# A change to a kernel

A Trainium2 kernel in raw Bass. Each change is traced through the code before it is run; then its result is given, and at the end why.

## The inputs

From the reference program:

~~~python
kernel_name = 'mk_macaron_d1_jaxref_r4_d4a4eb'
~~~

The reference program's inputs, by name, type and shape:

~~~text
L0_attn_x: float32 [2, 2048, 256]
L0_attn_norm_w: float32 [256]
L0_attn_W_in: float32 [1024, 256]
L0_attn_conv_w: float32 [512, 1, 4]
L0_attn_conv_b: float32 [512]
L0_attn_W_dt: float32 [512, 512]
L0_attn_b_dt: float32 [512]
L0_attn_W_B: float32 [16, 512]
L0_attn_W_C: float32 [16, 512]
L0_attn_A_log: float32 [512, 16]
L0_attn_D_param: float32 [512]
L0_attn_W_out: float32 [256, 512]
L0_attn_residual_scale: float32 []
L0_ffn_w1: float32 [1024, 256]
L0_ffn_b1: float32 [1024]
L0_ffn_w2: float32 [256, 1024]
L0_ffn_b2: float32 [256]
~~~

## The kernel

This version passes the check below. Parts that the changes do not touch are left out, as marked.

~~~python
from contextlib import ExitStack
import concourse.bass as bass
from concourse import mybir
F32 = mybir.dt.float32
ALU = mybir.AluOpType
ACT = mybir.ActivationFunctionType
P = 128
B, L, D = 2, 2048, 256
E = 512
N = 16
H = 1024
TAPS = 4
KD, KE, KH = D // P, E // P, H // P
TT = 256
TILES = L // TT
G = B * TT // P
# ... lines 17 to 19 left out
ROWS = KE * B * N
CB = 12
CT = CB * S
BLOCKS = -(-L // S)
PAIRS_BODY = 12
BODY = 2 * CB
TURNS = BLOCKS // BODY
TAIL = -(-(BLOCKS - TURNS * BODY) // 2) * 2
CHUNKS = 2 * TURNS + -(-TAIL // CB)
LP = (CHUNKS * CB + 1) * S + 8
HALF = CT // 2
DT_MID, DT_HALF = (0.1 + 0.001) / 2, (0.1 - 0.001) / 2
# ... lines 32 to 40 stand in the diff
    def sync(self):
        self.eng.wait_ge(self.sem, self.base + self.n)
    def done(self):
        assert self.n == self.per, (self.n, self.per)
def hold(eng, settled, sem, value):
    if not isinstance(value, int):
        value = eng.to_reg(value)
        eng.wait_ge(*settled)
    eng.wait_ge(sem, value)
class FfnWeights:
    def __init__(self, nc, ctx, dram, tag):
        def sb(name, shape):
            return ctx.enter_context(nc.sbuf_tensor(f"{tag}_{name}", shape, F32))
        def sem(name):
            return ctx.enter_context(nc.semaphore(f"{tag}_{name}"))
        self.dram = dram
        self.s1 = sb("s1", [P, KD, H])
# ... lines 58 to 65 left out
        self.loaded = sem("w_loaded")
# ... lines 67 to 73 left out
    def load(self, sp, w1n):
        d = self.dram
        sp.dma_start(w1n[:], d["w1"].rearrange("(m p) k -> p m k", p=P)).then_inc(self.loaded, 16)
        sp.dma_start(self.s1[:], d["w1T"].rearrange("(k p) h -> p k h", p=P)).then_inc(self.loaded, 16)
        sp.dma_start(self.s2[:], d["w2T"].rearrange("(k p) d -> p k d", p=P)).then_inc(self.loaded, 16)
        sp.dma_start(self.b1[:], d["b1"]).then_inc(self.loaded, 16)
        sp.dma_start(self.b2[:], d["b2"].broadcast_to([P, D])).then_inc(self.loaded, 16)
    def on_act(self, act, w1n, w2abs):
        act.wait_ge(self.loaded, 80)
# ... lines 83 to 89 left out
    def on_pool(self, pool):
# ... lines 91 to 94 left out
        pool.affine_select(out=self.ident[:], in_=self.ident[:], compare_op=ALU.not_equal, fill=1.0,
                           base=0, pattern=[[-1, P]], channel_multiplier=1).then_inc(self.consts, 1)
# ... lines 97 to 102 left out
    def on_dve(self, dve, psum):
        dve.wait_ge(self.abs1, KH)
        dve.wait_ge(self.loaded, 80)
# ... lines 106 to 110 left out
class RowNorm:
# ... lines 112 to 120 left out
    def stats(self, dve, ch, src, i):
        for g in range(G):
            ch.add(dve.bn_stats(self.st[:, g, :], src[:, g, :]))
        hold(dve, (self.consts, 1), ch.sem, ch.base + ch.n)
# ... lines 125 to 136 left out
class Ffn:
    DVE_STEPS = 2 * G + 1
    def __init__(self, nc, ctx, tag, w, psT, psM, psO):
        def sb(name, shape):
            return ctx.enter_context(nc.sbuf_tensor(f"{tag}_{name}", shape, F32))
        def sem(name):
            return ctx.enter_context(nc.semaphore(f"{tag}_{name}"))
        self.w, self.psT, self.psM, self.psO = w, psT, psM, psO
        self.xn = sb("xn", [P, G, D])
        self.xb = sb("xb", [P, G, D])
        self.xT = sb("xT", [P, KD, COLS])
        self.g = sb("g", [P, KH, COLS])
        self.norm = RowNorm(nc, ctx, f"{tag}_ln", 1e-5, w.mhalf[:], w.consts)
        self.chain = sem("dve_chain")
        self.xn_ready = sem("xn_ready")
        self.xb_ready = sem("xb_ready")
        self.turned = sem("turned")
        self.xT_ready = sem("xT_ready")
        self.up_done = sem("up_done")
        self.gelu_done = sem("gelu_done")
# ... lines 157 to 172 stand in the diff
                                  self.w.ident[:])
# ... lines 174 to 180 stand in the diff
        for m in range(KH):
            if m >= 2:
                pe.wait_ge(self.gelu_done, i * KH + m - 1)
            for k in range(KD):
                mm = pe.matmul(self.psM[:, m % 2, :], self.w.s1[:, k, m * P:(m + 1) * P], self.xT[:, k, :],
                               start=(k == 0), stop=(k == KD - 1))
            mm.then_inc(self.up_done, 1)
    def act_up(self, act, i):
# ... lines 189 to 211 stand in the diff
        def sb(name, shape):
            return ctx.enter_context(nc.sbuf_tensor(name, shape, F32))
        def sem(name):
            return ctx.enter_context(nc.semaphore(name))
        psT = ctx.enter_context(nc.psum_tensor("p_psT", [P, KD, COLS], F32))
        psM = ctx.enter_context(nc.psum_tensor("p_psM", [P, 2, COLS], F32))
        psB = ctx.enter_context(nc.psum_tensor("p_psB", [P, 2, COLS], F32))
        psO = ctx.enter_context(nc.psum_tensor("p_psO", [P, G, D], F32))
        w = FfnWeights(nc, ctx, dram, "fa")
        ffn = Ffn(nc, ctx, "fa", w, psT, psM, psO)
        ln2 = RowNorm(nc, ctx, "ln2", 1e-5, w.mhalf[:], w.consts)
        win = sb("win", [P, KD, 2 * E])
# ... lines 224 to 228 left out
        normw = sb("normw", [P, KD])
# ... lines 230 to 239 left out
        zT = sb("zT", [P, KD, COLS])
# ... lines 241 to 262 left out
        z_turned = sem("z_turned")
        zT_ready = sem("zT_ready")
        proj_done = sem("proj_done")
        proj_read = sem("proj_read")
        conv_done = sem("conv_done")
        halo_done = sem("halo_done")
        xc_ready = sem("xc_ready")
        act_chain = sem("act_chain")
        dve_chain = sem("p_dve_chain")
        sp_ready = sem("sp_ready")
        th_ready = sem("th_ready")
        l_ready = sem("l_ready")
        dt_ready = sem("dt_ready")
# ... lines 276 to 281 stand in the diff
        def steps(i):
            return bass.ds(i * TT, TT)
        with nc.Block() as block:
            @block.sync
            def _(sp):
                w.load(sp, w1n)
                for dst, src in ((win[:], dram["winT"].rearrange("(k p) m -> p k m", p=P)),
                                 (wdt[:], dram["wdtT"].rearrange("(k p) m -> p k m", p=P)),
                                 (wbc[:], dram["wbcT"].rearrange("(k p) m -> p k m", p=P)),
                                 (convw[:], dram["convw"]), (convb[:], dram["convb"]),
                                 (bdt[:], dram["bdt"]), (normw[:], dram["normw"])):
                    sp.dma_start(dst, src).then_inc(p_loaded, 16)
                sp.wait_ge(pad_zero, 1)
                n = LP - L
                zero = pad[:].rearrange("p a c -> p (a c)")[:, 0:KE * B * n].rearrange("p (a c) -> p a c", c=n)
                sp.dma_start(dram["dt"][:, :, L:LP], zero).then_inc(padded, 16)
# ... lines 298 to 305 stand in the diff
                                     ).then_inc(x_in, 16)
                    hold(sp, (w.loaded, 80), r_ready, i + 1)
                    for b in range(B):
                        sp.dma_start(dram["r"][b, steps(i), :].rearrange("(h p) d -> p h d", p=P),
                                     r[:, 2 * b:2 * b + 2, :]).then_inc(r_out, 16)
# ... lines 311 to 326 stand in the diff
                    hold(sp, (w.loaded, 80), s, n * TILES)
            @block.gpsimd
            def _(pool):
                w.on_pool(pool)
                with pool.Fori(0, TILES) as i:
                    ffn.norm.on_pool(pool, i)
                    ln2.on_pool(pool, i)
                    pool.wait_ge(ms_ready, i + 1)
                    pool.tensor_tensor(rr[:], v2[:], w.mhalf[:], ALU.pow).then_inc(rms_ready, 1)
            @block.tensor
            def _(pe):
                w.on_pe(pe, w2abs, psO[:, 0, :])
                pe.wait_ge(w.signs, 2)
# ... lines 340 to 346 stand in the diff
                    pe.wait_ge(zn_ready, i * G + G)
                    for k in range(KD):
                        for g in range(G):
# ... lines 350 to 370 stand in the diff
                    mm.then_inc(proj_done, 1)
            @block.scalar
            def _(act):
                w.on_act(act, w1n, w2abs)
                act.wait_ge(w.ready, 3)
                act.wait_ge(p_loaded, 16 * 7)
                act.wait_ge(bias_set, 1)
                with act.Fori(0, TILES) as i:
                    ch = Chain(act, act_chain, ACT_B, i)
# ... lines 380 to 390 stand in the diff
                            act.activation(xbuf[:, m, :, TAPS - 1:], psB[:, m % 2, :].rearrange("p (b t) -> p b t", b=B),
                                           ACT.Copy).then_inc(proj_read, 1)
# ... lines 393 to 410 stand in the diff
                    ch.sync()
                    act.activation(e[:], e[:], ACT.Ln, bias=w.ones[:, 0:1]).then_inc(l_ready, 1)
                    act.wait_ge(sp_ready, i + 1)
                    act.activation(e[:], v[:], ACT.Tanh, scale=SHARP / (DT_HALF + 1e-8),
                                   bias=dtbias[:]).then_inc(th_ready, 1)
                    ch.done()
            @block.vector
            def _(dve):
                dve.memset(pad[:], 0.0).then_inc(pad_zero, 1)
                dve.memset(xbuf[:, :, :, 0:TAPS - 1], 0.0).then_inc(halo_done, 1)
                dve.memset(dtbias[:], -DT_MID * SHARP / (DT_HALF + 1e-8)).then_inc(bias_set, 1)
                w.on_dve(dve, psO[:, 0, :])
                dve.wait_ge(p_loaded, 16 * 7)
                dve.wait_ge(padded, 48)
                with dve.Fori(0, TILES) as i:
                    ch = Chain(dve, dve_chain, DVE_B, i)
                    dve.wait_ge(x_in, i * 32 + 32)
                    ffn.dve_in(dve, xt, i)
                    ffn.dve_out(dve, x1, i)
                    dve.wait_ge(ffn.dst_ready, i + 1)
                    ln2.stats(dve, ch, x1, i)
                    ln2.apply(dve, x1, z, i, z_ready)
                    dve.wait_ge(z_ready, i * G + G)
                    for g in range(G):
                        ch.add(dve.tensor_tensor_reduce(out=sq[:, g, :], in0=z[:, g, :], in1=z[:, g, :], scale=1.0,
                                                        scalar=0.0, op0=ALU.mult, op1=ALU.add,
# ... lines 437 to 451 stand in the diff
                            src = xbuf[:, c, :, tap:tap + TT]
                            if tap == 0:
                                ins = dve.tensor_scalar(out, src, convw[:, c, 0:1], convb[:, c:c + 1],
                                                        ALU.mult, ALU.add)
                            else:
                                ins = dve.scalar_tensor_tensor(out=out, in0=src, scalar=convw[:, c, tap:tap + 1],
                                                               in1=out, op0=ALU.mult, op1=ALU.add)
                            if tap == TAPS - 1:
                                ins.then_inc(conv_done, 1)
                            else:
                                ch.add(ins)
                        if tap < TAPS - 1:
                            ch.sync()
                    dve.wait_ge(conv_done, i * KE + KE)
                    ch.add(dve.tensor_copy(sq[:, 0, 0:KE * B * (TAPS - 1)].rearrange("p (c b t) -> p c b t", c=KE, b=B),
                                           xbuf[:, :, :, TT:]))
                    ch.sync()
                    dve.tensor_copy(xbuf[:, :, :, 0:TAPS - 1],
                                    sq[:, 0, 0:KE * B * (TAPS - 1)].rearrange("p (c b t) -> p c b t", c=KE, b=B)
                                    ).then_inc(halo_done, 1)
                    dve.wait_ge(halo_done, i + 2)
                    dve.wait_ge(l_ready, i + 1)
# ... lines 474 to 483 stand in the diff
                    ch.done()
def scan_stage(nc, dram):
    with ExitStack() as ctx:
        def sb(name, shape):
            return ctx.enter_context(nc.sbuf_tensor(name, shape, F32))
        def sem(name):
            return ctx.enter_context(nc.semaphore(name))
        decay = sb("decay", [P, 2, CB, ROWS * W])
        dtc = sb("dtc", [P, KE * B, CT])
        uc = [sb(f"uc{h}", [P, KE * B, HALF]) for h in range(2)]
        bc = [sb(f"bc{q}", [P, 2, B * N, S]) for q in range(3)]
        inp = sb("inp", [P, ROWS, W])
# ... lines 496 to 512 left out
        s_in = sem("s_in")
# ... lines 514 to 521 left out
        tanh_done = sem("tanh_done")
        decay_ready = sem("decay_ready")
        inp_ready = sem("inp_ready")
        carry_ready = sem("carry_ready")
        h_ready = sem("h_ready")
        sq_ready = sem("sq_ready")
        sum_ready = sem("sum_ready")
        sum_copied = sem("sum_copied")
        root_ready = sem("root_ready")
        norm_ready = sem("norm_ready")
        inv_ready = sem("inv_ready")
        hc_ready = sem("hc_ready")
# ... lines 534 to 539 stand in the diff
        NCH = KE * N
        cut = [round(q * NCH / CB) for q in range(CB + 1)]
        with nc.Block() as block:
            @block.sync
            def _(sp):
                sp.dma_start(a16[:], dram["alog"]).then_inc(s_in, 16)
                sp.dma_start(u0[:], dram["u"][:, :, 0:2]).then_inc(s_in, 16)
                for b in range(B):
                    sp.dma_start(b0[:, b], dram["bc"][0:N, b:b + 1, 0:2].rearrange("n b t -> b n t")
                                 .broadcast_to([P, N, 2])).then_inc(s_in, 16)
                def relayout(c):
                    for q in range(2):
                        for b in range(B):
                            sp.dma_start(
                                dram["blk"][bass.ds(c * CB, CB), q, b, :, :].rearrange("k n t -> n k t"),
# ... lines 555 to 561 left out
                def load_bc(j, q):
                    sp.dma_start(bc[q][:], dram["blk"][bass.ds(j, 1)].rearrange("o q b n t -> o (q b n t)")
                                 .broadcast_to([P, 2 * B * N * S])).then_inc(bc_in[q], 16)
                load_dt(0)
                relayout(0)
                load_u(0, 0)
                sp.wait_ge(blk_out, 64)
                load_bc(0, 0)
                load_bc(1, 1)
                def turn(t, slots):
                    j0 = t * BODY
                    for s in range(slots):
# ... lines 574 to 610 stand in the diff
                pool.memset(ones[:], 1.0).then_inc(filled, 1)
                pool.memset(phalf[:], 0.5).then_inc(filled, 1)
                pool.wait_ge(filled, 3)
# ... lines 614 to 635 stand in the diff
                                       start=(n == 0), stop=(n == N - 1))
                    if n1 == N:
                        mm.then_inc(y_summed, 1)
                total(0)
                def turn(t, slots):
                    for s in range(slots):
                        if not (slots == TAIL and s == slots - 1):
                            total(t * BODY + s + 1)
                        if s % 2 == 0 and s > 0:
                            readout(t * 12 + s // 2 - 1, s // 2 - 1, N // 2, N)
                        if s % 2 == 1:
                            last = s == slots - 1
                            readout(t * 12 + s // 2, s // 2, 0, N if last else N // 2)
                with pe.Fori(0, TURNS) as t:
                    turn(t, BODY)
                turn(TURNS, TAIL)
            @block.scalar
            def _(act):
                act.wait_ge(s_in, 64)
                act.activation(a16[:], a16[:], ACT.Tanh, scale=SHARP / (A_HALF + 1e-8)).then_inc(a_steps, 1)
                act.wait_ge(a_steps, 1)
                act.activation(a16[:], a16[:], ACT.Exp, scale=A_HALF / SHARP).then_inc(a_steps, 1)
                act.wait_ge(a_steps, 3)
                def tanhs(c, q, lo, hi, blocks=CB):
                    for m in range(lo, hi):
                        k, n = m // N, m % N
                        act.activation(drow[:, q, 0:blocks, k, :, n, 1:].rearrange("p k b e -> p b k e"),
                                       dtc[:, k * B:(k + 1) * B, 0:blocks * S].rearrange("p b (k e) -> p b k e", e=S),
                                       ACT.Tanh, scale=a16[:, m:m + 1]).then_inc(tanh_done, 1)
                def decays(q, k):
                    ap = decay[:, q, k, :].rearrange("p (r e) -> p r e", e=W)[:, :, 1:]
# ... lines 667 to 674 stand in the diff
                act.wait_ge(dt_in, 16)
                tanhs(0, 0, 0, NCH)
                act.wait_ge(tanh_done, NCH)
                decays(0, 0)
                def turn(t, slots):
                    for s in range(slots):
                        c, cs, q = t * 2 + s // CB, s % CB, s // CB
                        more = slots == BODY or s // CB == 0
                        if cs == 0 and more:
                            act.wait_ge(dt_in, c * 16 + 32)
                            act.wait_ge(h_ready, c * CB + 1)
                        if cs < CB - 1 and s + 1 < slots:
                            decays(q, cs + 1)
                        if more:
                            tanhs(c + 1, 1 - q, cut[cs], cut[cs + 1],
                                  CB if slots == BODY else TAIL - CB)
                        if cs == CB - 1:
# ... lines 692 to 697 left out
                with act.Fori(0, TURNS) as t:
                    turn(t, BODY)
                turn(TURNS, TAIL)
            @block.vector
            def _(dve):
# ... lines 703 to 708 left out
                dve.wait_ge(s_in, 64)
# ... lines 710 to 720 left out
                                                 accum_out=ss[:, b:b + 1]).then_inc(sq_ready, 1)
                def copy_sum(c):
                    dve.wait_ge(sum_ready, c + 1)
                    dve.tensor_copy(qs[:], psQ[:, 0:B]).then_inc(sum_copied, 1)
                def inputs(k, q):
                    half, o = k // 6, k % 6 * S
                    dve.tensor_tensor(
                        inp[:, :, 1:].rearrange("p (c n) e -> p c n e", c=KE * B),
                        uc[half][:, :, o:o + S].unsqueeze(2).broadcast_to([P, KE * B, N, S]),
                        bc[q][:, 0].unsqueeze(1).broadcast_to([P, KE, B * N, S]),
                        ALU.mult).then_inc(inp_ready, 1)
# ... lines 732 to 745 stand in the diff
                squares(0)
                copy_sum(0)
                dve.wait_ge(u_in[0], 16)
                dve.wait_ge(bc_in[0], 16)
                inputs(0, 0)
                def turn(t, slots):
                    for s in range(slots):
                        j, c, cs, q = t * BODY + s, t * 2 + s // CB, s % CB, s // CB
                        last = slots == TAIL and s == slots - 1
                        scan(cs, q, j)
                        if not last:
                            squares(j + 1)
                        else:
# ... lines 759 to 767 stand in the diff
                            bc[s % 3][:, 1].unsqueeze(1).broadcast_to([P, KE, B * N, S]),
                            ALU.mult).then_inc(hc_ready, 1)
                        if last:
                            continue
                        copy_sum(j + 1)
                        k = (cs + 1) % CB
                        if k == 0:
                            dve.wait_ge(u_in[0], c * 16 + 32)
                        if k == 6:
                            dve.wait_ge(u_in[1], c * 16 + 16)
                        r, turns = (s + 1) % 3, t * 8 + (s + 1) // 3 + 1
                        dve.wait_ge(bc_in[r], turns * 16)
                        inputs(k, r)
                with dve.Fori(0, TURNS) as t:
                    turn(t, BODY)
                turn(TURNS, TAIL)
def post_stage(nc, dram, out):
    with ExitStack() as ctx:
        def sb(name, shape):
            return ctx.enter_context(nc.sbuf_tensor(name, shape, F32))
        def sem(name):
            return ctx.enter_context(nc.semaphore(name))
        psT = ctx.enter_context(nc.psum_tensor("q_psT", [P, KD, COLS], F32))
        psM = ctx.enter_context(nc.psum_tensor("q_psM", [P, 2, COLS], F32))
        psX = ctx.enter_context(nc.psum_tensor("q_psX", [P, G, D], F32))
        psO = ctx.enter_context(nc.psum_tensor("q_psO", [P, G, D], F32))
        w = FfnWeights(nc, ctx, dram, "fb")
        ffn = Ffn(nc, ctx, "fb", w, psT, psM, psO)
# ... lines 796 to 800 left out
        sg = sb("q_sg", [P, KE, COLS])
        r = sb("q_r", [P, G, D])
        x2 = sb("x2", [P, G, D])
        res = sb("res", [P, G, D])
        w1n = sb("q_w1n", [P, KH, D])
        w2abs = sb("q_w2abs", [P, KH, D])
        q_loaded = sem("q_loaded")
        scale_steps = sem("scale_steps")
        y_in, xc_in, sg_in, r_in = (sem(n) for n in ("q_y_in", "q_xc_in", "q_sg_in", "q_r_in"))
        skip_added = sem("skip_added")
        gated = sem("gated")
# ... lines 812 to 817 stand in the diff
            @block.sync
            def _(sp):
                w.load(sp, w1n)
                sp.dma_start(wout[:], dram["woutT"].rearrange("(k p) m -> p k m", p=P)).then_inc(q_loaded, 16)
                sp.dma_start(dpar[:], dram["dpar"]).then_inc(q_loaded, 16)
                sp.dma_start(rscale[:], dram["rscale"].broadcast_to([P, 1])).then_inc(q_loaded, 16)
                with sp.Fori(0, TILES) as i:
# ... lines 825 to 837 stand in the diff
                    hold(sp, (w.loaded, 80), ffn.dst_ready, i + 1)
# ... lines 839 to 845 stand in the diff
                with pool.Fori(0, TILES) as i:
                    ffn.norm.on_pool(pool, i)
            @block.tensor
            def _(pe):
                w.on_pe(pe, w2abs, psO[:, 0, :])
                pe.wait_ge(w.signs, 2)
# ... lines 852 to 858 stand in the diff
                                           start=(k == 0), stop=(k == KE - 1))
                    mm.then_inc(out_done, 1)
                    ffn.pe_in(pe, i)
                    ffn.pe_up(pe, i)
                    ffn.pe_down(pe, i)
            @block.scalar
            def _(act):
                w.on_act(act, w1n, w2abs)
                act.wait_ge(q_loaded, 48)
                act.activation(rscale[:], rscale[:], ACT.Exp, scale=-1.0).then_inc(scale_steps, 1)
                act.wait_ge(w.ready, 3)
                with act.Fori(0, TILES) as i:
                    ffn.act_in(act, i)
                    ffn.act_up(act, i)
            @block.vector
            def _(dve):
                w.on_dve(dve, psO[:, 0, :])
                dve.wait_ge(q_loaded, 48)
                dve.wait_ge(scale_steps, 1)
                dve.tensor_scalar(rscale[:], rscale[:], 1.0, None, ALU.add).then_inc(scale_steps, 1)
                dve.wait_ge(scale_steps, 2)
                dve.reciprocal(rscale[:], rscale[:]).then_inc(scale_steps, 1)
                dve.wait_ge(scale_steps, 3)
                dve.tensor_scalar(rscale[:], rscale[:], 0.5, None, ALU.mult).then_inc(scale_steps, 1)
                dve.wait_ge(scale_steps, 4)
                with dve.Fori(0, TILES) as i:
                    dve.wait_ge(y_in, i * 16 + 16)
                    dve.wait_ge(xc_in, i * 16 + 16)
                    dve.wait_ge(sg_in, i * 16 + 16)
# ... lines 888 to 903 stand in the diff
        return nc.dram_tensor(f"scratch_{name}", shape, F32, kind="Internal").ap()
    dram = dict(dram)
    dram["dt"] = scratch("dt", (P, KE * B, LP))
    dram["u"] = scratch("u", (P, KE * B, LP))
    dram["xc"] = scratch("xc", (P, KE * B, L))
    dram["sg"] = scratch("sg", (P, KE * B, L))
    dram["y"] = scratch("y", (P, KE * B, LP))
    dram["bc"] = scratch("bc", (2 * N, B, LP))
    dram["blk"] = scratch("blk", (CHUNKS * CB, 2, B, N, S))
    dram["r"] = scratch("r", (B, L, D))
    pre_stage(nc, dram)
    scan_stage(nc, dram)
    post_stage(nc, dram, out)
def kernel(L0_attn_x, L0_attn_norm_w, L0_attn_W_in, L0_attn_conv_w, L0_attn_conv_b, L0_attn_W_dt, L0_attn_b_dt,
# ... lines 918 to 927 left out
    ins = {
        "x": a(L0_attn_x), "normw": cols(L0_attn_norm_w, KD), "winT": a(L0_attn_W_in).T,
# ... lines 930 to 947 left out
~~~

## The check

Each version is built for the chip and then run in the instruction-level simulator with its race detector on. The run must end, and the outputs must be finite and agree with the reference within bounds. A version can fail by a data race, a semaphore race, a deadlock, NaN or inf, wrong values, a read of memory that it has not written, or a refusal by the build. The simulator fills memory that was never written with NaN and refuses most reads of bytes that still belong to an earlier tile. The race detector takes semaphore waits and drains, with what follows from them, as order. Queue order serves between TensorE's matmuls and transposes, except in the row-tile case below; on another engine it does not order a compute instruction's write after an earlier compute instruction's read, whatever the distance. It also counts as data races, when nothing orders them, two engines on one PSUM bank and 32-partition quadrant, reads included; two matmuls from different row tiles of one tiling mode into one bank and quadrant; and two Pool instructions in which different Q7 cores both read or both write the same 16 partitions, the cores being counted from each operand's start partition. A wait on an engine's compute instruction covers its earlier compute instructions. Most reads of SBUF or PSUM bytes last written under another tensor's name are refused, padding included.

## Change 1, to the kernel above

~~~diff
--- before.py
+++ after.py
@@ -32,9 +32,15 @@
 A_HALF = 5.0
 DTA_HALF = 8.0
 SHARP = 0.5
+FIRST = 1
+def prime(nc, sems):
+    engines = (nc.sync, nc.gpsimd, nc.vector, nc.scalar)
+    for k, s in enumerate(sems):
+        engines[k % 4].sem_inc(s, FIRST)
+    nc.all_engine_barrier()
 class Chain:
     def __init__(self, eng, sem, per, turn):
-        self.eng, self.sem, self.base, self.n, self.per = eng, sem, turn * per, 0, per
+        self.eng, self.sem, self.base, self.n, self.per = eng, sem, turn * per + FIRST, 0, per
     def add(self, ins):
         self.n += 1
         ins.then_inc(self.sem, 1)
@@ -157,16 +163,18 @@
         self.down_done = sem("down_done")
         self.scaled = sem("scaled")
         self.dst_ready = sem("dst_ready")
+    def primed(self):
+        return [self.turned, self.down_done, self.scaled, self.chain, self.xn_ready]
     def dve_in(self, dve, src, i):
         ch = Chain(dve, self.chain, self.DVE_STEPS, i)
         self.norm.stats(dve, ch, src, i)
-        dve.wait_ge(self.turned, i * KD)
+        dve.wait_ge(self.turned, FIRST + i * KD)
         self.norm.apply(dve, src, self.xn, i, self.xn_ready)
         ch.add(dve.tensor_tensor(self.xb[:], src[:],
                                  self.w.b2[:].unsqueeze(1).broadcast_to([P, G, D]), ALU.add))
         ch.done()
     def pe_in(self, pe, i):
-        pe.wait_ge(self.xn_ready, i * G + G)
+        pe.wait_ge(self.xn_ready, FIRST + i * G + G)
         for k in range(KD):
             for g in range(G):
                 mm = pe.transpose(self.psT[:, k, g * P:(g + 1) * P], self.xn[:, g, k * P:(k + 1) * P],
@@ -174,7 +182,7 @@
             mm.then_inc(self.turned, 1)
     def act_in(self, act, i):
         for k in range(KD):
-            act.wait_ge(self.turned, i * KD + k + 1)
+            act.wait_ge(self.turned, FIRST + i * KD + k + 1)
             act.activation(self.xT[:, k, :], self.psT[:, k, :], ACT.Copy).then_inc(self.xT_ready, 1)
     def pe_up(self, pe, i):
         pe.wait_ge(self.xT_ready, i * KD + KD)
@@ -189,23 +197,23 @@
         for m in range(KH):
             act.wait_ge(self.up_done, i * KH + m + 1)
             if m == 0:
-                act.wait_ge(self.down_done, i)
+                act.wait_ge(self.down_done, FIRST + i)
             act.activation(self.g[:, m, :], self.psM[:, m % 2, :], ACT.Gelu, bias=self.w.b1[:, m:m + 1],
                            scale=self.w.a1[:, m:m + 1]).then_inc(self.gelu_done, 1)
     def pe_down(self, pe, i):
         pe.wait_ge(self.gelu_done, i * KH + KH)
-        pe.wait_ge(self.scaled, i)
+        pe.wait_ge(self.scaled, FIRST + i)
         for g in range(G):
             for k in range(KH):
                 mm = pe.matmul(self.psO[:, g, :], self.g[:, k, g * P:(g + 1) * P], self.w.s2[:, k, :],
                                start=(k == 0), stop=(k == KH - 1))
         mm.then_inc(self.down_done, 1)
     def dve_out(self, dve, dst, i):
-        dve.wait_ge(self.down_done, i + 1)
+        dve.wait_ge(self.down_done, FIRST + i + 1)
         dve.tensor_tensor(dst[:], self.psO[:], self.w.a2[:].unsqueeze(1).broadcast_to([P, G, D]),
                           ALU.mult).then_inc(self.scaled, 1)
-        dve.wait_ge(self.scaled, i + 1)
-        dve.wait_ge(self.chain, i * self.DVE_STEPS + self.DVE_STEPS)
+        dve.wait_ge(self.scaled, FIRST + i + 1)
+        dve.wait_ge(self.chain, FIRST + i * self.DVE_STEPS + self.DVE_STEPS)
         dve.tensor_tensor(dst[:], dst[:], self.xb[:], ALU.add).then_inc(self.dst_ready, 1)
 def pre_stage(nc, dram):
     with ExitStack() as ctx:
@@ -276,6 +284,8 @@
         u_ready = sem("u_ready")
         r_out, sg_out, xc_out, bc_out, dt_out, u_out = (
             sem(n) for n in ("r_out", "sg_out", "xc_out", "bc_out", "dt_out", "u_out"))
+        prime(nc, ffn.primed() + [zT_ready, proj_read, sg_out, xc_out, u_ready, dt_ready, bc_out, r_out, z_turned,
+                                  xc_ready, dt_out, u_out, act_chain, dve_chain])
         DVE_B = 2 * G + G + TAPS * KE
         ACT_B = 2
         NP = 2 * KE + KE + 1
@@ -298,8 +308,8 @@
                 sp.dma_start(dram["u"][:, :, L:LP], zero).then_inc(padded, 16)
                 sp.dma_start(dram["bc"][:, :, L:LP], zero[0:2 * N, 0:B, :]).then_inc(padded, 16)
                 with sp.Fori(0, TILES) as i:
-                    hold(sp, (w.loaded, 80), ffn.xn_ready, i * G)
-                    hold(sp, (w.loaded, 80), ffn.chain, i * Ffn.DVE_STEPS)
+                    hold(sp, (w.loaded, 80), ffn.xn_ready, FIRST + i * G)
+                    hold(sp, (w.loaded, 80), ffn.chain, FIRST + i * Ffn.DVE_STEPS)
                     for b in range(B):
                         sp.dma_start(xt[:, 2 * b:2 * b + 2, :],
                                      dram["x"][b, steps(i), :].rearrange("(h p) d -> p h d", p=P)
@@ -311,16 +321,16 @@
                     def store(name, tile, done):
                         sp.dma_start(dram[name][:, :, steps(i)],
                                      tile.rearrange("p a (b t) -> p (a b) t", b=B)).then_inc(done, 16)
-                    hold(sp, (w.loaded, 80), proj_read, i * NP + 2 * KE)
+                    hold(sp, (w.loaded, 80), proj_read, FIRST + i * NP + 2 * KE)
                     store("sg", sg[:], sg_out)
-                    hold(sp, (w.loaded, 80), xc_ready, i + 1)
+                    hold(sp, (w.loaded, 80), xc_ready, FIRST + i + 1)
                     store("xc", xc[:], xc_out)
-                    hold(sp, (w.loaded, 80), proj_read, i * NP + NP)
+                    hold(sp, (w.loaded, 80), proj_read, FIRST + i * NP + NP)
                     sp.dma_start(dram["bc"][:, :, steps(i)],
                                  bcs[:].rearrange("p (b t) -> p b t", b=B)).then_inc(bc_out, 16)
-                    hold(sp, (w.loaded, 80), dt_ready, i + 1)
+                    hold(sp, (w.loaded, 80), dt_ready, FIRST + i + 1)
                     store("dt", dt[:], dt_out)
-                    hold(sp, (w.loaded, 80), u_ready, i + 1)
+                    hold(sp, (w.loaded, 80), u_ready, FIRST + i + 1)
                     store("u", u[:], u_out)
                 sp.wait_ge(padded, 48)
                 for s, n in ((r_out, 32), (sg_out, 16), (xc_out, 16), (bc_out, 16), (dt_out, 16), (u_out, 16)):
@@ -340,7 +350,7 @@
                 pe.wait_ge(w.ready, 3)
                 pe.wait_ge(p_loaded, 16 * 7)
                 with pe.Fori(0, TILES) as i:
-                    pe.wait_ge(zT_ready, i * KD)
+                    pe.wait_ge(zT_ready, FIRST + i * KD)
                     ffn.pe_in(pe, i)
                     ffn.pe_up(pe, i)
                     ffn.pe_down(pe, i)
@@ -350,21 +360,21 @@
                             mm = pe.transpose(psT[:, k, g * P:(g + 1) * P], zn[:, g, k * P:(k + 1) * P],
                                               w.ident[:])
                         mm.then_inc(z_turned, 1)
-                    pe.wait_ge(zT_ready, i * KD + KD)
+                    pe.wait_ge(zT_ready, FIRST + i * KD + KD)
                     for m in range(2 * KE):
-                        pe.wait_ge(proj_read, i * NP + m - 1 if m >= 2 else i * NP)
+                        pe.wait_ge(proj_read, FIRST + (i * NP + m - 1 if m >= 2 else i * NP))
                         for k in range(KD):
                             mm = pe.matmul(psB[:, m % 2, :], win[:, k, m * P:(m + 1) * P], zT[:, k, :],
                                            start=(k == 0), stop=(k == KD - 1))
                         mm.then_inc(proj_done, 1)
-                    pe.wait_ge(xc_ready, i + 1)
+                    pe.wait_ge(xc_ready, FIRST + i + 1)
                     for m in range(KE):
-                        pe.wait_ge(proj_read, i * NP + 2 * KE + m - 1)
+                        pe.wait_ge(proj_read, FIRST + i * NP + 2 * KE + m - 1)
                         for k in range(KE):
                             mm = pe.matmul(psB[:, m % 2, :], wdt[:, k, m * P:(m + 1) * P], xc[:, k, :],
                                            start=(k == 0), stop=(k == KE - 1))
                         mm.then_inc(proj_done, 1)
-                    pe.wait_ge(proj_read, i * NP + 3 * KE - 1)
+                    pe.wait_ge(proj_read, FIRST + i * NP + 3 * KE - 1)
                     for k in range(KE):
                         mm = pe.matmul(psB[0:2 * N, 0, :], wbc[:, k, :], xc[:, k, :],
                                        start=(k == 0), stop=(k == KE - 1))
@@ -380,11 +390,11 @@
                     ffn.act_in(act, i)
                     ffn.act_up(act, i)
                     for k in range(KD):
-                        act.wait_ge(z_turned, i * KD + k + 1)
+                        act.wait_ge(z_turned, FIRST + i * KD + k + 1)
                         act.activation(zT[:, k, :], psT[:, k, :], ACT.Copy,
                                        scale=normw[:, k:k + 1]).then_inc(zT_ready, 1)
                     act.wait_ge(halo_done, i + 1)
-                    act.wait_ge(sg_out, i * 16)
+                    act.wait_ge(sg_out, FIRST + i * 16)
                     for m in range(2 * KE):
                         act.wait_ge(proj_done, i * NP + m + 1)
                         if m < KE:
@@ -393,18 +403,18 @@
                         else:
                             act.activation(sg[:, m - KE, :], psB[:, m % 2, :], ACT.Silu).then_inc(proj_read, 1)
                     act.wait_ge(conv_done, i * KE + KE)
-                    act.wait_ge(xc_out, i * 16)
-                    act.wait_ge(u_ready, i)
+                    act.wait_ge(xc_out, FIRST + i * 16)
+                    act.wait_ge(u_ready, FIRST + i)
                     act.activation(xc[:], cv[:], ACT.Silu).then_inc(xc_ready, 1)
                     for m in range(KE):
                         act.wait_ge(proj_done, i * NP + 2 * KE + m + 1)
                         act.activation(v[:, m, :], psB[:, m % 2, :], ACT.Identity,
                                        bias=bdt[:, m:m + 1]).then_inc(proj_read, 1)
                     act.wait_ge(proj_done, i * NP + NP)
-                    act.wait_ge(bc_out, i * 16)
+                    act.wait_ge(bc_out, FIRST + i * 16)
                     act.activation(bcs[:], psB[0:2 * N, 0, :], ACT.Copy).then_inc(proj_read, 1)
-                    act.wait_ge(proj_read, i * NP + NP - 1)
-                    act.wait_ge(dt_ready, i)
+                    act.wait_ge(proj_read, FIRST + i * NP + NP - 1)
+                    act.wait_ge(dt_ready, FIRST + i)
                     ch.add(act.activation(e[:], v[:], ACT.Abs))
                     ch.sync()
                     ch.add(act.activation(e[:], e[:], ACT.Exp, scale=-1.0))
@@ -437,15 +447,15 @@
                                                         accum_out=ss[:, g:g + 1]))
                     ch.sync()
                     dve.tensor_scalar(v2[:], ss[:], 1.0 / D, 1e-6, ALU.mult, ALU.add).then_inc(ms_ready, 1)
-                    dve.wait_ge(r_out, i * 32)
+                    dve.wait_ge(r_out, FIRST + i * 32)
                     dve.tensor_tensor(r[:], x1[:], z[:], ALU.add).then_inc(r_ready, 1)
                     dve.wait_ge(rms_ready, i + 1)
-                    dve.wait_ge(z_turned, i * KD)
+                    dve.wait_ge(z_turned, FIRST + i * KD)
                     for g in range(G):
                         dve.tensor_scalar(zn[:, g, :], z[:, g, :], rr[:, g:g + 1], None,
                                           ALU.mult).then_inc(zn_ready, 1)
-                    dve.wait_ge(proj_read, i * NP + KE)
-                    dve.wait_ge(xc_ready, i)
+                    dve.wait_ge(proj_read, FIRST + i * NP + KE)
+                    dve.wait_ge(xc_ready, FIRST + i)
                     for tap in range(TAPS):
                         for c in range(KE):
                             out = cv[:, c, :].rearrange("p (b t) -> p b t", b=B)
@@ -474,10 +484,10 @@
                     dve.scalar_tensor_tensor(out=v[:], in0=v[:], scalar=0.0, in1=e[:], op0=ALU.max,
                                              op1=ALU.add).then_inc(sp_ready, 1)
                     dve.wait_ge(th_ready, i + 1)
-                    dve.wait_ge(dt_out, i * 16)
+                    dve.wait_ge(dt_out, FIRST + i * 16)
                     dve.tensor_scalar(dt[:], e[:], DT_HALF / SHARP, DT_MID, ALU.mult, ALU.add).then_inc(dt_ready, 1)
-                    dve.wait_ge(dt_ready, i + 1)
-                    dve.wait_ge(u_out, i * 16)
+                    dve.wait_ge(dt_ready, FIRST + i + 1)
+                    dve.wait_ge(u_out, FIRST + i * 16)
                     dve.tensor_tensor(u[:], dt[:], xc[:], ALU.mult).then_inc(u_ready, 1)
                     for _ in range(DVE_B - ch.n):
                         ch.add(dve.nop())
@@ -534,6 +544,7 @@
         y_summed = sem("y_summed")
         y_copied = sem("y_copied")
         y_out = sem("y_out")
+        prime(nc, [inp_ready, hc_ready, inv_ready, sum_copied, y_copied, y_out, y_summed])
         def rows(ap):
             return ap.rearrange("p (c b n) e -> p c b n e", c=KE, b=B)
         drow = decay[:].rearrange("p q k (c b n e) -> p q k c b n e", c=KE, b=B, e=W)
@@ -574,37 +585,37 @@
                         c, cs = t * 2 + s // CB, s % CB
                         more = slots == BODY or s // CB == 0
                         if cs == 0:
-                            hold(sp, (s_in, 64), inp_ready, c * CB)
+                            hold(sp, (s_in, 64), inp_ready, FIRST + c * CB)
                             load_u(c, 1)
                             if more:
                                 hold(sp, (s_in, 64), tanh_done, c * NCH + NCH)
                                 load_dt(c + 1)
                                 relayout(c + 1)
                         if cs == 6 and more:
-                            hold(sp, (s_in, 64), inp_ready, c * CB + 6)
+                            hold(sp, (s_in, 64), inp_ready, FIRST + c * CB + 6)
                             load_u(c + 1, 0)
                         if s + 2 < slots or slots == BODY:
                             if cs == CB - 2:
                                 hold(sp, (s_in, 64), blk_out, c * 64 + 128)
-                            hold(sp, (s_in, 64), hc_ready, j0 + s)
+                            hold(sp, (s_in, 64), hc_ready, FIRST + j0 + s)
                             load_bc(j0 + s + 2, (s + 2) % 3)
                         if s == 14:
-                            hold(sp, (s_in, 64), y_copied, t * 12 + 6)
+                            hold(sp, (s_in, 64), y_copied, FIRST + t * 12 + 6)
                             sp.dma_start(dram["y"][:, :, bass.ds(t * 2 * CT, CT)], yc[:]).then_inc(y_out, 16)
                         if s == BODY - 1:
-                            hold(sp, (s_in, 64), y_copied, t * 12 + 12)
+                            hold(sp, (s_in, 64), y_copied, FIRST + t * 12 + 12)
                             sp.dma_start(dram["y"][:, :, bass.ds(t * 2 * CT + CT, CT)], yc[:]).then_inc(y_out, 16)
                 with sp.Fori(0, TURNS) as t:
                     turn(t, BODY)
                 turn(TURNS, TAIL)
                 pairs = TAIL // 2
-                sp.wait_ge(y_copied, TURNS * 12 + 6)
+                sp.wait_ge(y_copied, FIRST + TURNS * 12 + 6)
                 sp.dma_start(dram["y"][:, :, TURNS * 2 * CT:TURNS * 2 * CT + CT], yc[:]).then_inc(y_out, 16)
-                sp.wait_ge(y_copied, TURNS * 12 + pairs)
+                sp.wait_ge(y_copied, FIRST + TURNS * 12 + pairs)
                 last = TAIL * S - CT
                 sp.dma_start(dram["y"][:, :, TURNS * 2 * CT + CT:TURNS * 2 * CT + CT + last],
                              yc[:, :, 0:last]).then_inc(y_out, 16)
-                sp.wait_ge(y_out, 16 * (2 * TURNS + 2))
+                sp.wait_ge(y_out, FIRST + 16 * (2 * TURNS + 2))
             @block.gpsimd
             def _(pool):
                 pool.memset(ident[:], 0.0).then_inc(filled, 1)
@@ -614,22 +625,22 @@
                 pool.affine_select(out=ident[:], in_=ident[:], compare_op=ALU.not_equal, fill=1.0,
                                    base=0, pattern=[[-1, P]], channel_multiplier=1).then_inc(consts, 1)
                 with pool.Fori(0, TURNS * BODY + TAIL) as c:
-                    pool.wait_ge(sum_copied, c + 1)
+                    pool.wait_ge(sum_copied, FIRST + c + 1)
                     pool.tensor_tensor(nrm[:], qs[:], phalf[:], ALU.pow).then_inc(root_ready, 1)
                     hold(pool, (filled, 3), root_ready, c + 1)
-                    pool.wait_ge(inv_ready, c)
+                    pool.wait_ge(inv_ready, FIRST + c)
                     pool.tensor_scalar(cl[:], nrm[:], 1e-8, 20.0, ALU.add, ALU.max).then_inc(norm_ready, 1)
             @block.tensor
             def _(pe):
                 pe.wait_ge(consts, 1)
                 def total(c):
                     pe.wait_ge(sq_ready, c * B + B)
-                    pe.wait_ge(sum_copied, c)
+                    pe.wait_ge(sum_copied, FIRST + c)
                     pe.matmul(psQ[:, 0:B], ones[:], ss[:], start=True, stop=True).then_inc(sum_ready, 1)
                 def readout(p, pl, n0, n1):
                     if n0 == 0:
-                        pe.wait_ge(hc_ready, p * 2 + 2)
-                        pe.wait_ge(y_copied, p - 1 if pl >= 2 else (p if pl == 0 else p - 1))
+                        pe.wait_ge(hc_ready, FIRST + p * 2 + 2)
+                        pe.wait_ge(y_copied, FIRST + (p - 1 if pl >= 2 else (p if pl == 0 else p - 1)))
                     for n in range(n0, n1):
                         rhs = hc[:, pl % 2].rearrange("p (c n) t -> p c n t", n=N)[:, :, n, :]
                         mm = pe.matmul(psY[:, pl % 2, 0:KE * B * 2 * S], ident[:], rhs,
@@ -667,8 +678,8 @@
                     act.activation(ap, ap, ACT.Exp, scale=DTA_HALF / SHARP).then_inc(decay_ready, 1)
                 def copy_y(t, pl):
                     if pl % 6 == 0:
-                        act.wait_ge(y_out, t * 32 + pl // 6 * 16)
-                    act.wait_ge(y_summed, t * PAIRS_BODY + pl + 1)
+                        act.wait_ge(y_out, FIRST + t * 32 + pl // 6 * 16)
+                    act.wait_ge(y_summed, FIRST + t * PAIRS_BODY + pl + 1)
                     act.activation(yc[:, :, (pl % 6) * 2 * S:(pl % 6 + 1) * 2 * S],
                                    psY[:, pl % 2, 0:KE * B * 2 * S].rearrange("p (c t) -> p c t", t=2 * S),
                                    ACT.Copy).then_inc(y_copied, 1)
@@ -732,14 +743,14 @@
                 def scan(k, q, j):
                     dve.wait_ge(norm_ready, j + 1)
                     dve.reciprocal(rc[:], cl[:]).then_inc(inv_ready, 1)
-                    dve.wait_ge(inv_ready, j + 1)
+                    dve.wait_ge(inv_ready, FIRST + j + 1)
                     for b in range(B):
                         dve.tensor_scalar(rows(inp[:])[:, :, b, :, 0], rows(h[:])[:, :, b, :, S], rc[:, b:b + 1], 20.0,
                                           ALU.mult, ALU.mult).then_inc(carry_ready, 1)
                     dve.wait_ge(carry_ready, j * B + B)
-                    dve.wait_ge(inp_ready, j + 1)
+                    dve.wait_ge(inp_ready, FIRST + j + 1)
                     dve.wait_ge(decay_ready, j + 1)
-                    dve.wait_ge(hc_ready, j)
+                    dve.wait_ge(hc_ready, FIRST + j)
                     dve.tensor_tensor_scan(h[:].rearrange("p r e -> p (r e)"),
                                            decay[:, q, k, :], inp[:].rearrange("p r e -> p (r e)"),
                                            0.0, ALU.mult, ALU.add).then_inc(h_ready, 1)
@@ -759,9 +770,9 @@
                             dve.wait_ge(h_ready, j + 2)
                         pl = s // 2
                         if s % 2 == 0 and pl >= 2:
-                            dve.wait_ge(y_summed, t * 12 + pl - 1)
+                            dve.wait_ge(y_summed, FIRST + t * 12 + pl - 1)
                         elif s % 2 == 0:
-                            dve.wait_ge(y_summed, t * 12)
+                            dve.wait_ge(y_summed, FIRST + t * 12)
                         dve.tensor_tensor(
                             hc[:, pl % 2, :, s % 2 * S:(s % 2 + 1) * S].rearrange("p (c r) e -> p c r e", c=KE),
                             h[:, :, 0:S].rearrange("p (c r) e -> p c r e", c=KE),
@@ -812,6 +823,7 @@
         out_done = sem("out_done")
         x2_ready = sem("x2_ready")
         stored = sem("stored")
+        prime(nc, ffn.primed() + [skip_added, gated, out_done, x2_ready, stored])
         def steps(i):
             return bass.ds(i * TT, TT)
         with nc.Block() as block:
@@ -825,13 +837,13 @@
                     def load(name, tile, done):
                         sp.dma_start(tile[:].rearrange("p a (b t) -> p (a b) t", b=B),
                                      dram[name][:, :, steps(i)]).then_inc(done, 16)
-                    hold(sp, (w.loaded, 80), skip_added, i * KE)
+                    hold(sp, (w.loaded, 80), skip_added, FIRST + i * KE)
                     load("xc", xc, xc_in)
-                    hold(sp, (w.loaded, 80), gated, i)
-                    hold(sp, (w.loaded, 80), out_done, i)
+                    hold(sp, (w.loaded, 80), gated, FIRST + i)
+                    hold(sp, (w.loaded, 80), out_done, FIRST + i)
                     load("y", ys, y_in)
                     load("sg", sg, sg_in)
-                    hold(sp, (w.loaded, 80), x2_ready, i)
+                    hold(sp, (w.loaded, 80), x2_ready, FIRST + i)
                     for b in range(B):
                         sp.dma_start(r[:, 2 * b:2 * b + 2, :],
                                      dram["r"][b, steps(i), :].rearrange("(h p) d -> p h d", p=P)).then_inc(r_in, 16)
@@ -839,7 +851,7 @@
                     for b in range(B):
                         sp.dma_start(out[b, steps(i), :].rearrange("(h p) d -> p h d", p=P),
                                      res[:, 2 * b:2 * b + 2, :]).then_inc(stored, 16)
-                sp.wait_ge(stored, 32 * TILES)
+                sp.wait_ge(stored, FIRST + 32 * TILES)
             @block.gpsimd
             def _(pool):
                 w.on_pool(pool)
@@ -852,7 +864,7 @@
                 pe.wait_ge(w.ready, 3)
                 pe.wait_ge(q_loaded, 48)
                 with pe.Fori(0, TILES) as i:
-                    pe.wait_ge(gated, i + 1)
+                    pe.wait_ge(gated, FIRST + i + 1)
                     for g in range(G):
                         for k in range(KE):
                             mm = pe.matmul(psX[:, g, :], ys[:, k, g * P:(g + 1) * P], wout[:, k, :],
@@ -888,16 +900,16 @@
                     for k in range(KE):
                         dve.scalar_tensor_tensor(out=ys[:, k, :], in0=xc[:, k, :], scalar=dpar[:, k:k + 1],
                                                  in1=ys[:, k, :], op0=ALU.mult, op1=ALU.add).then_inc(skip_added, 1)
-                    dve.wait_ge(skip_added, i * KE + KE)
+                    dve.wait_ge(skip_added, FIRST + i * KE + KE)
                     dve.tensor_tensor(ys[:], ys[:], sg[:], ALU.mult).then_inc(gated, 1)
-                    dve.wait_ge(out_done, i + 1)
+                    dve.wait_ge(out_done, FIRST + i + 1)
                     dve.wait_ge(r_in, i * 32 + 32)
-                    dve.wait_ge(ffn.chain, i * Ffn.DVE_STEPS)
+                    dve.wait_ge(ffn.chain, FIRST + i * Ffn.DVE_STEPS)
                     dve.scalar_tensor_tensor(out=x2[:], in0=psX[:], scalar=rscale[:], in1=r[:], op0=ALU.mult,
                                              op1=ALU.add).then_inc(x2_ready, 1)
-                    dve.wait_ge(x2_ready, i + 1)
+                    dve.wait_ge(x2_ready, FIRST + i + 1)
                     ffn.dve_in(dve, x2, i)
-                    dve.wait_ge(stored, i * 32)
+                    dve.wait_ge(stored, FIRST + i * 32)
                     ffn.dve_out(dve, res, i)
 def build(nc, dram, out):
     def scratch(name, shape):
~~~

### Trace

1. Hunks in order, with FIRST = 1.
- Top: adds `prime`, one `sem_inc(s, FIRST)` per listed semaphore, round robin over sync, gpsimd, vector and scalar, then `all_engine_barrier`. `Chain.base` gains +1.
- `Ffn`: `primed()` lists turned, down_done, scaled, chain, xn_ready; waits on them gain +1.
- pre_stage: primes those and zT_ready, proj_read, sg_out, xc_out, u_ready, dt_ready, bc_out, r_out, z_turned, xc_ready, dt_out, u_out, act_chain, p_dve_chain.
- pre_stage SP, PE, ACT, DVE loops: waits on those gain +1. The closing drain `hold(sp, ..., s, n * TILES)` is unchanged.
- scan_stage: primes inp_ready, hc_ready, inv_ready, sum_copied, y_copied, y_out, y_summed; their waits gain +1 on all five engines.
- post_stage: primes the ffn list and skip_added, gated, out_done, x2_ready, stored; waits gain +1.
No buffer, PSUM bank, shape or data index changes.

2. Method. A primed semaphore starts at 1. A shifted wait on it means what it meant before. An unshifted wait on a primed semaphore passes one count early. A shifted wait on an unprimed one needs one count too many. Each semaphore is checked for both.

3. `Chain`. Its printed users are `self.chain`, `act_chain` and `dve_chain`. All three are in the primed lists. `sync` waits `base + n`, and so does the `hold` in `stats`: DVE_STEPS = 2·4+1 = 9, so trip 0 after four `bn_stats` waits 5 there, and the count is 1+4. `stats` uses `ch.base + ch.n` and follows the shift. Trip 7 ends at 1+72 = 73, which `dve_out` asks for as 1+63+9. RowNorm lines 112 to 120 and 125 to 136 are left out; any chain there is not judged.

4. `Ffn`. turned: `dve_in` waits 1+2i, `act_in` 2+2i+k; after trip 0 the count is 3, and k=1 waits 3. down_done: ACT waits 1+i, DVE 2+i. scaled: PE 1+i, DVE 2+i. xn_ready: PE 1+4i+4, SP 1+4i. xT_ready, up_done, gelu_done and dst_ready are neither primed nor shifted. `apply` receives xn_ready as an argument, and its body is left out. The printed waits agree.

5. pre_stage compute semaphores. NP = 8+4+1 = 13. proj_read: PE at m=2, trip 0 waits 1+1 = 2, the first read done; at trip 7 the last wait is 1+91+11 = 103, within the final 1+104. SP, ACT and DVE waits all carry FIRST. zT_ready, z_turned, xc_ready, dt_ready and u_ready: every printed wait is shifted. halo_done, conv_done, proj_done, r_ready and zn_ready stay as they were. These close.

6. scan_stage. inp_ready, hc_ready, inv_ready, sum_copied, y_copied and y_summed are shifted at each printed wait on SP, Pool, PE, ACT and DVE. Example: `total(0)` waits sum_copied ≥ 1, met by the prime; Pool at c=0 waits 2, met by `copy_sum(0)`. Lines 692 to 720 are partly left out. The final wait on y_out is shifted to 1+16(2·TURNS+2). In post_stage, skip_added, gated, out_done, x2_ready and stored are shifted everywhere, the last at 1+256 = 257. No deadlock follows from the printed counts.

7. Are the waits on DMA semaphores still whole? r_out, sg_out, xc_out, bc_out, dt_out, u_out, y_out and stored now start at 1 and take increments of 16. In the loops: `act.wait_ge(sg_out, FIRST + i * 16)` waits 1, 17, ..., 113, which are exactly the prime plus i full DMAs. r_out waits 1, 33, ..., 225, the prime plus both stores of each trip. The arithmetic holds. The Trainium skill, "DMA: Bandwidth & Descriptors", gives as rule that a DMA semaphore is dedicated, is 0 at first DMA use and is waited on at multiples of 16. The change departs from this on eight semaphores, which now also take an increment from an engine sequencer. Whether the build enforces that rule, the Trainium skill does not say.

8. The pre_stage drain. The lines are
`for s, n in ((r_out, 32), (sg_out, 16), ...)` and `hold(sp, (w.loaded, 80), s, n * TILES)`.
They are unchanged, while all six semaphores are primed. TILES = 2048/256 = 8. r_out ends at 1+256 = 257 and the wait asks 256. The other five end at 1+128 = 129 and the wait asks 128. Before the last store lands, sg_out stands at 113; the store lifts it to 129. So 128 lies inside the last DMA's 16 counts.

9. What does a wait for 128 guarantee? The same skill page states that the participating DMA engines each post +1 independently and only the full 16 means that all data has landed. With the prime counted, 128 is reached at 15 of 16 posts of the trip 7 store. For r_out, 256 is reached with 31 of 32 posts of two stores in flight, and either store can be the short one. The threshold is not a value at which a definite set of increments has completed. Every run executes this wait, since it follows the SP loop without a condition.

10. What depends on the drain? The trip 7 stores write `dram["u"]`, `"dt"`, `"bc"`, `"xc"`, `"sg"` at columns 1792:2048 and `"r"` at those rows. No in-loop wait covers them: the largest ones are 113 and 225, covering trips 0 to 6. scan_stage reads dt, u and bc by `load_dt`, `load_u`, `relayout`, and post_stage loads xc, sg and r. The barrier in the next `prime` gathers the engines; that it waits for DMA completion is not shown. The stores also still read `u`, `dt`, `sg`, `xc`, `bcs`, `r` in SBUF, whose space the scan tensors may take. Those conflicts would come after the short wait, as its consequence.

11. The increments themselves. Each `sem_inc` precedes `all_engine_barrier`, and every wait sits in the later `Block`, so trip 0 waits for 1 come after the barrier. A semaphore number released by pre_stage may be handed to scan_stage and primed there while one post of a trip 7 store is outstanding, which is again an effect of step 8. Whether values are cleared between stages is not printed.

12. Weighing. All paired shifts are consistent, so no hang and no wrong order arises inside the loops. A refusal for priming DMA semaphores rests on builder behaviour that is not shown. The printed fault is the unshifted drain: thresholds 256 and 128 against totals 257 and 129, met on every schedule at the end of pre_stage. It is a wait that a partial set of DMA increments can satisfy, and it comes before any unordered DRAM read in scan_stage. The forecast is a semaphore race on a store semaphore such as r_out, with a data race on the scratch tensors second.

Verdict before the run: it fails with a semaphore race (chance of passing: 17 in 100).

### Result

The version failed with a semaphore race.

~~~text
SemaphoreRace: SP (I-164) waits for semaphore $146 r_out >= 256, which can be met part-way through SP (I-131) (incremented it to 241), SP (I-132) (incremented it to 257): on hardware the wait may pass before all of it has landed.
~~~

## Trying a fix

Steps 8 and 9 found this: the unshifted drain asks `r_out` for 256, inside SP I-132's rise from 241 to 257. `FIRST` must be added at `hold(sp, (w.loaded, 80), s, n * TILES)`, which also mends the other five primed store semaphores' 128 against 129.

~~~diff
--- before.py
+++ after.py
@@ -335,5 +335,5 @@
                 sp.wait_ge(padded, 48)
                 for s, n in ((r_out, 32), (sg_out, 16), (xc_out, 16), (bc_out, 16), (dt_out, 16), (u_out, 16)):
-                    hold(sp, (w.loaded, 80), s, n * TILES)
+                    hold(sp, (w.loaded, 80), s, FIRST + n * TILES)
             @block.gpsimd
             def _(pool):
~~~

The drain now waits for 257 on `r_out` and 129 on the other five, the exact totals of prime plus stores, so it requires every store in full and cannot hang. The other printed waits on primed semaphores carry `FIRST`. What remains is that the failed run stopped in `pre_stage`: priming reused semaphores in the two later stages, or a shift missing among the left-out lines, could still fail. A pass is more likely. Chance of passing: 80 in 100.

The patched version passed the check.

The run confirms that the patched drain clears the check, and that the later stages' primes pass it too; the patched version was not run on a chip. The patch cures the fault: 257 and 129 are the full totals, so no partial set of posts meets them. It gives up no overlap and no part of the change. The one edit serves all six semaphores, and the printed code shows no other place to mend.

## Why change 1 failed

The rule is in the message and in the Trainium skill, "DMA: Bandwidth & Descriptors": each DMA engine posts its count separately, and only the full count means all data has landed. Before the change the counts started at 0, so `n * TILES` was each full total.

On a chip the wait can also pass early; whether data is damaged depends on what the stage boundary waits for, which is not printed (not run). That page also says a DMA semaphore must be 0 at first use; the patched version still primes eight, and the checker does not object.

The trace in hindsight. Steps 8 and 9 decided it, and they hold.

The doubt of steps 7 and 12 about a refusal is settled: the build accepts primed DMA semaphores, which the patched version keeps; their safety on a chip stays open. Steps 3, 4 and 6 left omitted lines unjudged, and the pass shows no checker fault there. Step 10 relied on the unprinted bodies of `load_dt` and `load_u` and guessed at SBUF reuse; step 11 guessed at semaphore reuse. Those follow-on conflicts were not run, and the repair removes the short wait behind them.

To carry over. When a change gives semaphores a starting offset, check every wait on each primed semaphore, including unchanged drain lines that reach it through a loop variable. On a DMA semaphore a threshold one short falls inside the last transfer's 16 counts.
